# A change to a kernel

A Trainium2 kernel in raw Bass. Each change is traced through the code before it is run; then its result is given, and at the end why.

## The inputs

From the reference program:

~~~python
kernel_name = 'mk_xattn_ffn_d2_seqx_r8_e2f99d'
~~~

The reference program's inputs, by name, type and shape:

~~~text
x: float32 [4, 256, 256]
ctx_2048: float32 [4, 256, 256]
mask_BxS2_if1: int32 [4, 256]
L0_xattn_w_q: float32 [256, 256]
L0_xattn_w_k: float32 [64, 256]
L0_xattn_w_v: float32 [64, 256]
L0_xattn_w_o: float32 [256, 256]
L0_xattn_b_o: float32 [256]
L0_ffn_w1: float32 [704, 256]
L0_ffn_w2: float32 [704, 256]
L0_ffn_w3: float32 [256, 704]
L1_xattn_wq: float32 [256, 2048]
L1_xattn_wk: float32 [256, 512]
L1_xattn_wv: float32 [256, 512]
L1_xattn_wo: float32 [2048, 256]
L1_xattn_wk_ctx: float32 [256, 512]
L1_xattn_wv_ctx: float32 [256, 512]
L1_xattn_q_norm_w: float32 [128]
L1_xattn_k_norm_w: float32 [128]
L1_ffn_expert_wealth: float32 [8]
L1_ffn_conf_W: float32 [8, 256]
L1_ffn_conf_b: float32 [8]
L1_ffn_base_gate: float32 [256, 896]
L1_ffn_base_up: float32 [256, 896]
L1_ffn_base_down: float32 [896, 256]
L1_ffn_gate_A: float32 [8, 256, 64]
L1_ffn_gate_B: float32 [8, 64, 896]
L1_ffn_up_A: float32 [8, 256, 64]
L1_ffn_up_B: float32 [8, 64, 896]
L1_ffn_down_A: float32 [8, 896, 64]
L1_ffn_down_B: float32 [8, 64, 256]
~~~

## The kernel

This version passes the check below. Parts that the changes do not touch are left out, as marked.

~~~python
import numpy as np
import concourse.bass as bass
from concourse import mybir
from contextlib import ExitStack
F32 = mybir.dt.float32
BF16 = mybir.dt.bfloat16
I32 = mybir.dt.int32
ALU = mybir.AluOpType
ACT = mybir.ActivationFunctionType
AX = mybir.AxisListType
ds = bass.ds
P = 128
B, S, D = 4, 256, 256
NT = B * S // P
TB = S // P
# ... lines 16 to 32 left out
MT1 = HID1 // P
# ... lines 34 to 36 left out
class Chain:
    def __init__(self, eng, sem, i, per, start=0):
        self.eng, self.sem, self.i, self.per, self.start, self.k = eng, sem, i, per, start, 0
    def add(self, ins):
        ins.then_inc(self.sem, 1)
        self.k += 1
    def wait(self):
        self.eng.wait_ge(self.sem, self.i * self.per + self.start + self.k)
    def link(self, ins):
        self.add(ins)
        self.wait()
# ... lines 48 to 51 left out
    def done(self, n=None):
        assert self.k == (self.per if n is None else n), f"{self.sem}: the body adds {self.k}"
# ... lines 54 to 57 left out
class Program:
# ... lines 59 to 61 left out
    def sb(self, name, shape, dt=F32, ctx=None):
        return (ctx or self.top).enter_context(self.nc.sbuf_tensor(name, shape, dt))
# ... lines 64 to 68 left out
        if dt == BF16:
            v = v.bitcast(BF16)
        names = "abcd"[:len(shape)]
        return v.rearrange(f"p ({' '.join(names)}) -> p {' '.join(names)}", **dict(zip(names, shape)))
    def ps(self, name, shape, ctx, dt=F32):
# ... lines 74 to 93 stand in the diff
            chain.add(ins)
def split_weights(p, g, chunks, raw):
    def load(n):
        src, hi, lo, view = chunks[n - first]
        g.dma_start(view(raw[:, n % 2, :]), src).then_inc(p.weight_in[n % 2], 16)
        g.dma_start(hi, src).then_inc(p.weight_in[n % 2], 16)
    first, last = p.split, p.split + len(chunks)
    load(first)
    for n in range(first, last):
        src, hi, lo, view = chunks[n - first]
        if n + 1 < last:
# ... lines 105 to 108 left out
        g.tensor_tensor(lo, view(raw[:, n % 2, :]), hi, ALU.subtract).then_inc(p.weight_split, 1)
    g.wait_ge(p.weight_split, last)
    p.split = last
def setup(p):
    nc, a = p.nc, p.a
    p.X = p.sb("X", [P, NT, D])
    p.identf = p.sb("identf", [P, P])
# ... lines 116 to 124 stand in the diff
    p.split = 0
    p.room = p.sb("room", [P, ROOM // 4])
    p.used = 0
    p.CTS = p.carve([2, KD, B * S])
# ... lines 129 to 136 left out
def first_attention(p):
    nc, a = p.nc, p.a
    with ExitStack() as c:
        sb = lambda n, s, dt=F32: p.sb(n, s, dt, c)
# ... lines 141 to 143 left out
        Vaug = sb("Vaug", [P, NT, G0, 32])
# ... lines 145 to 151 left out
        with ExitStack() as c1:
            CT = p.sb("CT", [P, KD, B * S], F32, c1)
            wk = p.sb("wk0", [P, KD, G0 * HD0], F32, c1)
            wv = p.sb("wv0", [P, KD, G0 * HD0], F32, c1)
            mask_i = p.sb("mask_i", [P, NT], I32, c1)
            mask_r = p.sb("mask_r", [1, B * S], I32, c1)
            valid = p.sb("valid", [P, NT], F32, c1)
            pad_row = p.sb("pad_row", [1, B * S], BF16, c1)
# ... lines 160 to 168 stand in the diff
            (s_x, s_wq, s_wo, s_ct, s_wk, s_m, s_eng, s_v, s_k, s_khi, s_kr, s_kout, s_kin, s_rows, s_zero,
             s_valid, s_va, s_dch, s_cts, s_var, s_sd, s_rstd, s_xn, s_tr, s_xT, s_q, s_qhi, s_qr, s_qp, s_qout, s_qinA, s_qinB, s_qinC) = \
                p.sems(c1, "x0 wq0 wo0 ct0 wk0 m0 eng0 v0 k0 khi0 kr0 kout0 kin0 rows0 zero0 valid0 va0 dch0 cts0 "
                           "var0 sd0 rstd0 xn0 tr0 xT0 q0 qhi0 qr0 qp0 qout0 qinA0 qinB0 qinC0")
# ... lines 173 to 177 left out
            with nc.Block() as block:
                @block.sync
                def _(sp):
# ... lines 181 to 193 left out
                    with sp.Fori(0, B) as b:
                        sp.wait_ge(s_qp, b * 2 + 2)
                        sp.dma_start(q_scr[:, :, :, ds(b * S, S)].rearrange("a h p t -> p (a h) t"),
                                     qp[:, :, :, ds(b, 1), :].rearrange("p a h o t -> p (a h) (o t)")).then_inc(s_qout, 16)
# ... lines 198 to 202 left out
                def _(act):
                    act.dma_start(p.X[:, :, :], a["x"].rearrange("(t p) d -> p t d", p=P)).then_inc(s_x, 16)
# ... lines 205 to 208 left out
                    act.wait_ge(s_var, 1)
                    act.activation(rstd[:, 0, :], mv[:, :, 1], ACT.Sqrt, bias=p.eps[:, 0:1]).then_inc(s_sd, 1)
# ... lines 211 to 213 left out
                    def turned(b):
                        act.wait_ge(s_tr, b + 1)
                        act.activation(xT[:, :, :], bank[4][:, :].rearrange("p (k n) -> p k n", k=KD), ACT.Copy).then_inc(s_xT, 1)
                    def body(b, nxt):
                        act.wait_ge(s_q, b + 1)
                        act.activation(qp[:, 0, :, ds(b, 1), :].rearrange("p h o n -> p h (o n)"), bank[5][:, :].rearrange("p (h n) -> p h n", h=2),
                                       ACT.Copy, scale=HD0 ** -0.5).then_inc(s_qhi, 1)
                        if nxt is not None:
# ... lines 222 to 229 left out
                def _(g):
                    g.memset(p.eps[:, 0:1], 1e-5).then_inc(s_eng, 1)
                    g.memset(p.eps[:, 1:2], HD1 * 1e-6).then_inc(s_eng, 1)
                    g.memset(p.eps[:, 2:3], 1e-6).then_inc(s_eng, 1)
# ... lines 234 to 258 left out
                def _(v):
# ... lines 260 to 262 left out
                    for t in range(NT):
                        v.bn_stats(stats[:, t, :], p.X[:, t, :]).then_inc(s_dch, 1)
                    v.wait_ge(s_dch, NT)
                    for t in range(NT):
                        v.bn_aggr(mv[:, t, :], stats[:, t, :]).then_inc(s_var if t == NT - 1 else s_dch, 1)
                    v.memset(Vaug[:, :, :, :], 0.0).then_inc(s_dch, 1)
                    v.wait_ge(s_m, 32)
                    v.tensor_scalar(pad_row[:, :], mask_r[:, :], 0.0, NEG, ALU.is_equal, ALU.mult).then_inc(s_valid, 1)
                    v.tensor_scalar(valid[:, :], mask_i[:, :], 0.0, None, ALU.not_equal).then_inc(s_dch, 1)
                    v.wait_ge(s_sd, 1)
                    v.reciprocal(rstd[:, 1, :], rstd[:, 0, :]).then_inc(s_rstd, 1)
                    for n in range(2):
                        cols = slice(n * 512, (n + 1) * 512)
                        v.wait_ge(s_khi, n + 1)
                        v.tensor_tensor(kr[:, n, :], bank[2 + n][0:64, :], kp[:, 0, cols], ALU.subtract).then_inc(s_kr, 1)
# ... lines 278 to 280 left out
                        v.tensor_tensor(kp[:, 2, cols], kr[:, n, :], kp[:, 1, cols], ALU.subtract).then_inc(s_kr, 1)
                    v.wait_ge(s_dch, 2 * NT + 1)
                    v.wait_ge(s_v, 1)
                    v.tensor_tensor(Vaug[:, :, :, 0:8], bank[0][:, :].rearrange("p (t g d) -> p t g d", t=NT, g=G0),
                                    valid[:, :].rearrange("p (t a b) -> p t a b", a=1, b=1).broadcast_to([P, NT, G0, 8]),
                                    ALU.mult).then_inc(s_va, 1)
                    v.tensor_copy(Vaug[:, :, :, 8:9], valid[:, :].rearrange("p (t a b) -> p t a b", a=1, b=1).broadcast_to([P, NT, G0, 1])).then_inc(s_va, 1)
                    v.wait_ge(s_rstd, 1)
                    def normed(b):
                        for t in range(TB):
                            one = lambda r: r[:, ds(2 * b + t, 1), :].rearrange("p o n -> p (o n)")
                            v.tensor_scalar(p.xn[:, t, :], one(p.X), mv[:, ds(2 * b + t, 1), 0:1].rearrange("p a o -> p (a o)"),
                                            rstd[:, 1, ds(2 * b + t, 1)], ALU.subtract, ALU.mult).then_inc(s_xn, 1)
                    def body(b, nxt):
                        if nxt is not None:
                            v.wait_ge(s_tr, b + 1)
# ... lines 297 to 300 left out
                        v.scalar_tensor_tensor(qr[:, :, :], psq, HD0 ** -0.5, part(0), ALU.mult, ALU.subtract).then_inc(s_qr, 1)
# ... lines 302 to 304 left out
                        v.tensor_tensor(part(2), qr[:, :, :], part(1), ALU.subtract).then_inc(s_qp, 1)
# ... lines 306 to 311 left out
                    v.tensor_tensor(p.CTS[:, 1, :, :], CT[:, :, :], p.CTS[:, 0, :, :], ALU.subtract).then_inc(s_cts, 1)
                @block.tensor
                def _(pe):
# ... lines 315 to 328 left out
                    def turn(b):
                        pe.wait_ge(s_xn, b * TB + TB)
# ... lines 331 to 333 left out
                        mm.then_inc(s_tr, 1)
# ... lines 335 to 346 left out
        with ExitStack() as c2:
# ... lines 348 to 358 left out
            with nc.Block() as block:
# ... lines 360 to 409 left out
                def _(v):
                    def maxima(b, n):
                        h, j = n // HALF, n % HALF
                        for i in range(3):
                            v.wait_ge(s_a, b * 3 * NG + 3 * n + i + 1)
                            if i == 0:
                                v.tensor_reduce(NM[:, :, 0, h, j, :].rearrange("p e q -> p q e"),
                                                bank[3][:, :].rearrange("p (q e n) -> p q e n", q=2, e=2), AX.X, ALU.max, negate=True).then_inc(s_fa, 1)
                            else:
                                v.tensor_reduce(NM[:, :, 1, h, j, i - 1], bank[3 + i][:, :].rearrange("p (e n) -> p e n", e=2),
                                                AX.X, ALU.max, negate=True).then_inc(s_fa, 1)
                    def normalise(b, h, ch):
                        v.wait_ge(s_t, b * 2 + h + 1)
                        for qb in range(TB):
                            T = bank[6 + qb][:, :].rearrange("p (m d) -> p m d", d=32)
                            ch.link(v.reciprocal(rinv[:, qb, :], T[:, :, 8]))
                            v.tensor_tensor(AO[:, qb, h * P:(h + 1) * P].rearrange("p (m d) -> p m d", d=8), T[:, :, 0:8],
                                            rinv[:, qb, :].rearrange("p (m o) -> p m o", o=1).broadcast_to([P, 16, 8]), ALU.mult).then_inc(s_ao, 1)
                    def body(b, nxt):
                        ch = Chain(v, s_dch, b, 4)
                        v.tensor_copy(VS[:, :, :, :, :].rearrange("p h k j d -> p k h (j d)"),
                                      Vaug[:, ds(2 * b, 2), :, :].rearrange("p k (h j) d -> p k h (j d)", h=2)).then_inc(s_vs, 1)
# ... lines 432 to 438 left out
                        v.tensor_tensor(x, bank[7][:, :].rearrange("p (t d) -> p t d", t=TB), x, ALU.add).then_inc(s_xr, 1)
# ... lines 440 to 445 left out
                def _(pe):
                    def maxima(b, n):
# ... lines 448 to 458 left out
                        for pp in range(2):
# ... lines 460 to 464 left out
                            q = Qst[:, h, 2 * j + pp, ds(b, 1), P:S].rearrange("p o n -> p (o n)")
                            pe.matmul(o[:, :], q, Kst[:, :, h, j, ds(b, 1), :].rearrange("p e o n -> p (e o) n"), start=True, stop=False)
# ... lines 467 to 472 left out
                    def scores(b, n):
                        h, j = n // HALF, n % HALF
                        qs = Qst[:, h, 2 * j:2 * j + 2, ds(b, 1), :].rearrange("p j o n -> p (j o) n")
                        for e in range(2):
                            if n >= 1:
                                pe.wait_ge(s_e, b * 3 * NG + 3 * n - 2 + e)
                            pe.matmul(bank[e][:, :], Kst[:, e, h, j, ds(b, 1), 0:P].rearrange("p o n -> p (o n)"), qs, start=True, stop=False)
# ... lines 480 to 484 left out
                        for e in range(2):
                            mm = pe.matmul(bank[2][:, e * S:(e + 1) * S], Kst[:, e, h, j, ds(b, 1), P:S].rearrange("p o n -> p (o n)"),
# ... lines 487 to 522 left out
                    def body(b, nxt):
                        pe.wait_ge(s_ndma, b * 64 + 64)
                        fill = iter(range(NG))
                        def between():
                            if nxt is not None:
# ... lines 528 to 539 left out
                        if nxt is not None:
                            turn_maxima(nxt)
                        output(b)
                    for n in range(NG):
                        maxima(0, n)
# ... lines 545 to 551 stand in the diff
        sb = lambda n, s, dt=F32: p.sb(n, s, dt, c)
        W12 = sb("W12", [P, KD, 2 * HID0], BF16)
        W3 = sb("W3", [P, HT0, D], BF16)
        mean = sb("mean", [P, 3])
        inv = sb("inv", [P, 3])
        w12, w3 = p.w12, p.w3
        with ExitStack() as c1:
            asum = p.sb("asum", [P, 3], F32, c1)
            ones = p.sb("ones", [P, P], F32, c1)
            tot = p.ps("tot", [P, 512], c1)
            (s_d, s_sum, s_tot, s_mean) = p.sems(c1, "d4 sum4 tot4 mean4")
            def ternary(eng, raw, out, m, link):
                link(eng.tensor_scalar(raw, raw, inv[:, m:m + 1], 1.0, ALU.mult, ALU.min))
                link(eng.tensor_scalar(raw, raw, -1.0, MAGIC, ALU.max, ALU.add))
                return eng.tensor_scalar(out, raw, MAGIC, None, ALU.subtract)
            with nc.Block() as block:
                @block.vector
                def _(v):
                    ch = Chain(v, s_d, 0, 0)
                    ch.add(v.memset(ones[:, :], 1.0))
                    for m in range(2):
                        ch.add(v.tensor_reduce(asum[:, m:m + 1], w12[:, :, m * HID0:(m + 1) * HID0], AX.XY, ALU.add, apply_absolute_value=True))
                    ch.add(v.tensor_reduce(asum[:, 2:3], w3[:, :, :], AX.XY, ALU.add, apply_absolute_value=True))
# ... lines 575 to 577 left out
                    ch.link(v.tensor_scalar(mean[:, :], tot[:, 0:3], 1.0 / (D * HID0), 1e-5, ALU.mult, ALU.max))
                    v.reciprocal(inv[:, :], mean[:, :]).then_inc(s_mean, 1)
                    v.wait_ge(s_mean, 1)
                    for m in range(2):
                        cols = slice(m * HID0, (m + 1) * HID0)
                        ch.add(ternary(v, w12[:, :, cols], W12[:, :, cols], m, ch.link))
# ... lines 584 to 591 left out
        hq = sb("hq", [P, TB, D], BF16)
# ... lines 593 to 600 left out
        (s_var, s_sd, s_xn, s_dch, s_hq, s_tr, s_hqT, s_a, s_sa, s_sil, s_h2, s_ht, s_h2T, s_y, s_x, s_tern) = \
            p.sems(c, "var5 sd5 xn5 dch5 hq5 tr5 hqT5 a5 sa5 sil5 h25 ht5 h2T5 y5 x5 tern5")
        with nc.Block() as block:
            @block.gpsimd
            def _(g):
                ch = Chain(g, s_tern, 0, 0)
# ... lines 607 to 621 stand in the diff
                        act.activation(sil[:, t, :], G[t][:, 0:HID0], ACT.Silu, scale=sa[:, 2 * t:2 * t + 1]).then_inc(s_sil, 1)
                    if nxt is not None:
                        turned(nxt)
                    for t in range(TB):
                        act.wait_ge(s_ht, b * TB + t + 1)
# ... lines 627 to 640 stand in the diff
                    ch.link(v.tensor_scalar(am[:, :], am[:, :], 1e-5, None, ALU.max))
                    ch.link(v.reciprocal(qs[:, 0:TB], am[:, :]))
                    ch.link(v.tensor_scalar(qs[:, 0:TB], qs[:, 0:TB], 127.0, None, ALU.mult))
                    ch.link(v.tensor_scalar(qs[:, TB:2 * TB], am[:, :], 1.0 / 127.0, None, ALU.mult))
                    for t in range(TB):
                        ch.add(v.tensor_scalar(q[:, t, :], p.xn[:, t, :], qs[:, t:t + 1], -128.0, ALU.mult, ALU.max))
                    ch.wait()
                    ch.link(v.tensor_scalar(q[:, :, :], q[:, :, :], 127.0, MAGIC, ALU.min, ALU.add))
                    v.tensor_scalar(hq[:, :, :], q[:, :, :], MAGIC, None, ALU.subtract).then_inc(s_hq, 1)
                def scales(b, ch):
                    ch.add(v.tensor_scalar(sa[:, 0:2 * TB:2], qs[:, TB:2 * TB], mean[:, 0:1], None, ALU.mult))
                    v.tensor_scalar(sa[:, 1:2 * TB:2], qs[:, TB:2 * TB], mean[:, 1:2], None, ALU.mult).then_inc(s_sa, 1)
                    v.wait_ge(s_sa, b + 1)
                def body(b, nxt):
# ... lines 655 to 660 stand in the diff
                        ch.add(v.scalar_tensor_tensor(h[:, t, :], U[t][:, 0:HID0], sa[:, 2 * t + 1:2 * t + 2], sil[:, t, :], ALU.mult, ALU.mult))
                    ch.wait()
                    ch.link(v.tensor_reduce(hm[:, 0, :], h[:, :, :], AX.X, ALU.max, apply_absolute_value=True))
                    ch.link(v.tensor_scalar(hm[:, 0, :], hm[:, 0, :], 1e-5, None, ALU.max))
                    ch.link(v.reciprocal(hm[:, 1, :], hm[:, 0, :]))
                    ch.add(v.tensor_scalar(hm[:, 2, :], hm[:, 1, :], 127.0, None, ALU.mult))
                    ch.link(v.tensor_scalar(hm[:, 3, :], hm[:, 0, :], 1.0 / 127.0, mean[:, 2:3], ALU.mult, ALU.mult))
                    for t in range(TB):
                        ch.add(v.tensor_scalar(h[:, t, :], h[:, t, :], hm[:, 2, t:t + 1], -128.0, ALU.mult, ALU.max))
                    ch.wait()
                    ch.link(v.tensor_scalar(h[:, :, :], h[:, :, :], 127.0, MAGIC, ALU.min, ALU.add))
                    for t in range(TB):
                        v.tensor_scalar(h2[:, t, :], h[:, t, :], MAGIC, None, ALU.subtract).then_inc(s_h2, 1)
                    for t in range(TB):
                        v.wait_ge(s_y, b * TB + t + 1)
                        v.scalar_tensor_tensor(xt(b, t), U[t][:, 0:D], hm[:, 3, t:t + 1], xt(b, t), ALU.mult, ALU.add).then_inc(s_x, 1)
                    if nxt is not None:
# ... lines 678 to 683 stand in the diff
            @block.tensor
            def _(pe):
                def turn(b):
                    pe.wait_ge(s_hq, b + 1)
# ... lines 688 to 691 left out
                    mm.then_inc(s_tr, 1)
                def body(b, nxt):
# ... lines 694 to 703 left out
                    if nxt is not None:
# ... lines 705 to 707 left out
                    for t in range(TB):
# ... lines 709 to 714 left out
                        pe.wait_ge(s_h2T, b * TB + t + 1)
                        for k in range(HT0):
                            n = min(P, HID0 - k * P)
                            mm = pe.matmul(U[t][:, 0:D], h2T[0:n, t, k, :], W3[0:n, k, :], start=(k == 0), stop=(k == HT0 - 1))
# ... lines 719 to 726 stand in the diff
    CHUNKS = ("k", "kc", "v", "vc", "q0", "q1", "q2", "q3")
    with ExitStack() as c:
        sb = lambda n, s, dt=F32: p.sb(n, s, dt, c)
        CQ = sb("CQ", [P, TB, HD1])
# ... lines 731 to 735 left out
        R = sb("R", [P, 3, CH])
# ... lines 737 to 744 left out
        bias = sb("bias", [P, 2, 4])
        sm = sb("sm", [P, 2, 4])
        rs = sb("rs", [P, 2, 4])
# ... lines 748 to 754 left out
        with ExitStack() as c1:
            rope = p.sb("rope", [P, TB, 4, 64], F32, c1)
            qkw = p.sb("qkw", [1, 2 * HD1], F32, c1)
            (s_w, s_wr, s_r, s_t, s_m) = p.sems(c1, "w6 wr6 r6 t6 m6")
            with nc.Block() as block:
# ... lines 760 to 770 left out
                def _(v):
# ... lines 772 to 774 left out
                    for w, C_, S_ in ((0, CQ, SQ), (1, CK, SK)):
                        for t in range(TB):
                            v.tensor_tensor(C_[:, t, :], rope[:, t, 0:2, :].rearrange("p a n -> p (a n)"), WR[:, w, :], ALU.mult).then_inc(s_t, 1)
                            v.tensor_tensor(S_[:, t, 0:64], rope[:, t, 2, :], WR[:, w, 64:128], ALU.mult).then_inc(s_t, 1)
                            v.tensor_tensor(S_[:, t, 64:128], rope[:, t, 3, :], WR[:, w, 0:64], ALU.mult).then_inc(s_t, 1)
# ... lines 780 to 783 left out
        NU = KV1 * TB
        KTS = [2 + 1 + u % TB for u in range(NU)]
        EV = sum(KTS)
        FIRST = [sum(KTS[:u]) for u in range(NU)]
        (s_var, s_sd, s_xn, s_dch, s_tr, s_hhi, s_hlo, s_pj, s_sq, s_vhi, s_vev, s_pf, s_rt, s_ro, s_ri, s_rT, s_rhi, s_rlo,
# ... lines 789 to 803 left out
        with nc.Block() as block:
            @block.gpsimd
            def _(g):
# ... lines 807 to 811 left out
                for w in range(2):
                    for t in range(ET1):
                        r0 = (w * ET1 + t) * P
                        chunks.append((a["gu_B"][r0:r0 + P, :], p.WB[:, 0, w, t, :], p.WB[:, 1, w, t, :], lambda r: r[:, 0:HID1]))
# ... lines 816 to 824 stand in the diff
                def project(b):
                    def hi_of(n):
                        t, ch = rsteps[n]
                        act.wait_ge(s_rT, b * NR + n + 1)
                        act.activation(place(t, ch, 0), bank[5 + n % 2][:, :].rearrange("p (h n) -> p h n", h=4), ACT.Copy).then_inc(s_rhi, 1)
                    r = 0
                    for n, (t, ch) in enumerate(steps):
# ... lines 832 to 837 left out
                        for h in range(4):
                            ins = act.activation(junk[:, h, :], bk[:, h * HD1:(h + 1) * HD1], ACT.Square, accum_out=ssq[:, t, h0 + h:h0 + h + 1])
                        ins.then_inc(s_sq, 1)
                        act.wait_ge(s_sq, b * NR + r + 1)
                        if ch[0] == "k":
                            act.activation(rms[:, t, h0:h0 + 4], ssq[:, t, h0:h0 + 4], ACT.Sqrt, bias=p.eps[:, 2:3], scale=1.0 / HD1).then_inc(s_rt, 1)
                        else:
                            act.activation(rms[:, t, h0:h0 + 4], ssq[:, t, h0:h0 + 4], ACT.Sqrt, bias=p.eps[:, 1:2]).then_inc(s_rt, 1)
# ... lines 846 to 850 left out
                def attend(b, nxt):
                    def exps(u, s):
# ... lines 853 to 855 left out
                        act.wait_ge(s_nb, b * 2 * NU + w + 1)
                        for i in range(2):
                            h = 2 * s + i
                            ins = act.activation(Pr[:, u % 2, h, 0:nk], bank[2 * s + i][:, 0:nk], ACT.Exp, bias=bias[:, u % 2, h:h + 1],
                                                 scale=rk[:, t, 2 * KV1 + REP1 * g + h:2 * KV1 + REP1 * g + h + 1], accum_out=sm[:, u % 2, h:h + 1])
                        ins.then_inc(s_e, 1)
# ... lines 862 to 869 left out
                    for u in range(NU):
                        evac(u, 0)
                        evac(u, 1)
                        if u + 1 < NU:
                            exps(u + 1, 0)
                        if u == NU - 1 and nxt is not None:
                            turned(nxt)
                        evac(u, 2)
                        if u + 1 < NU:
                            exps(u + 1, 1)
                        evac(u, 3)
                        g, t = u // TB, u % TB
# ... lines 882 to 903 stand in the diff
                def add_result(b):
                    v.wait_ge(s_y, b + 1)
                    x = p.X[:, ds(2 * b, TB), :]
                    v.tensor_tensor(x, bank[7][:, :].rearrange("p (t d) -> p t d", t=TB), x, ALU.add).then_inc(s_x, 1)
                def project(b, prev, ch_):
                    def lo_of(n):
                        t, ch = rsteps[n]
                        v.wait_ge(s_rhi, b * NR + n + 1)
                        v.tensor_tensor(place(t, ch, 1), bank[5 + n % 2][:, :].rearrange("p (h n) -> p h n", h=4), place(t, ch, 0), ALU.subtract).then_inc(s_rlo, 1)
                    r = nv = 0
                    for n, (t, ch) in enumerate(steps):
                        if ch[0] == "v":
# ... lines 916 to 918 left out
                            v.tensor_tensor(V[:, 1, row, :], bank[1 + n % 4][:, :], V[:, 0, row, :], ALU.subtract).then_inc(s_vev, 1)
# ... lines 920 to 927 left out
                        if ch == "kc":
                            ch_.add(v.tensor_tensor(Rf, bf, full(WR[:, 1, :]), ALU.mult))
                        else:
                            C_, S_ = (CK, SK) if ch == "k" else (CQ, SQ)
                            ch_.add(v.tensor_tensor(Rf, bf, full(C_[:, t, :]), ALU.mult))
                            ch_.add(v.tensor_tensor(R2h[:, :, 0, :], bk[:, :, 1, :], full(S_[:, t, 0:64]), ALU.mult))
                            ch_.add(v.tensor_tensor(R2h[:, :, 1, :], bk[:, :, 0, :], full(S_[:, t, 64:128]), ALU.mult))
                        v.wait_ge(s_rt, b * NR + r + 1)
                        ins = v.reciprocal(rk[:, t, h0:h0 + 4], rms[:, t, h0:h0 + 4])
                        ins.then_inc(s_pf, 1)
                        ch_.wait()
                        if ch == "k":
                            ch_.link(v.tensor_tensor(R[:, r % 3, :], R[:, r % 3, :], R2[:, :], ALU.add))
                        if ch[0] == "k":
                            v.wait_ge(s_pf, b * NR + r + 1)
                            v.tensor_tensor(Rf, Rf, rk[:, t, h0:h0 + 4].rearrange("p (h o) -> p h o", o=1).broadcast_to([P, 4, HD1]), ALU.mult).then_inc(s_ro, 1)
                        else:
                            v.tensor_tensor(R[:, r % 3, :], R[:, r % 3, :], R2[:, :], ALU.add).then_inc(s_ro, 1)
# ... lines 946 to 951 left out
                    if prev is not None:
                        add_result(prev)
                def attend(b, nxt, ch_):
                    def maxima(u, s):
# ... lines 956 to 958 left out
                        v.wait_ge(s_s, b * 2 * NU + w + 1)
                        for i in range(2):
                            ch_.add(v.tensor_reduce(nm[:, u % 2, 2 * s + i:2 * s + i + 1], bank[2 * s + i][:, 0:nk], AX.X, ALU.max, negate=True))
                        ch_.wait()
                        h = 2 * KV1 + REP1 * g + 2 * s
                        v.tensor_tensor(bias[:, u % 2, 2 * s:2 * s + 2], nm[:, u % 2, 2 * s:2 * s + 2], rk[:, t, h:h + 2], ALU.mult).then_inc(s_nb, 1)
                    def norms(u, s):
                        nk = KTS[u] * P
                        v.wait_ge(s_e, b * 2 * NU + 2 * u + s + 3)
                        ch_.link(v.reciprocal(rs[:, u % 2, 2 * s:2 * s + 2], sm[:, u % 2, 2 * s:2 * s + 2]))
                        for h in (2 * s, 2 * s + 1):
                            v.tensor_scalar(Pr[:, u % 2, h, 0:nk], Pr[:, u % 2, h, 0:nk], rs[:, u % 2, h:h + 1], None, ALU.mult).then_inc(s_p, 1)
                    def evac(u, k):
                        i = FIRST[u] + k
                        if k < KTS[u]:
                            v.wait_ge(s_evA, b * EV + i + 1)
                            v.tensor_tensor(PTs[:, 1, i % 4, :], bank[4 + i % 2][:, :], PTs[:, 0, i % 4, :], ALU.subtract).then_inc(s_evD, 1)
# ... lines 976 to 979 left out
                    for u in range(NU):
                        g, t = u // TB, u % TB
                        if u + 1 < NU:
                            maxima(u + 1, 0)
                        evac(u, 0)
                        if u + 1 < NU:
                            maxima(u + 1, 1)
                        evac(u, 1)
                        if u + 1 < NU:
                            norms(u + 1, 0)
                        if u == NU - 1 and nxt is not None:
# ... lines 991 to 993 left out
                        if u + 1 < NU:
                            norms(u + 1, 1)
                        v.wait_ge(s_ohi, b * NU + u + 1)
                        hd = slice(REP1 * g, REP1 * g + REP1)
# ... lines 998 to 1004 stand in the diff
                    if nxt is not None:
                        project(nxt, b, ch_)
                        ch_.done()
                    else:
                        add_result(b)
# ... lines 1010 to 1016 stand in the diff
                rounds(v, body)
            @block.tensor
            def _(pe):
                def turned(b):
                    pe.wait_ge(s_xn, b + 1)
                    for k in range(KD):
                        for t in range(TB):
                            mm = pe.transpose(bank[0][:, k * S + t * P:k * S + (t + 1) * P], p.xn[:, t, k * P:(k + 1) * P], p.identf[:, :])
                    mm.then_inc(s_tr, 1)
# ... lines 1026 to 1034 left out
                def project(b, prev):
# ... lines 1036 to 1044 left out
                    for n, (t, ch) in enumerate(steps):
# ... lines 1046 to 1050 left out
                        if ch[-1] == "c":
                            act_ = lambda part, k: p.CTS[:, part, k, ds(b * S + t * P, P)]
# ... lines 1053 to 1062 left out
                        if prev is not None:
                            if n == 0:
                                pe.wait_ge(s_olo, prev * NU + NU)
# ... lines 1066 to 1077 left out
                def attend(b, nxt):
                    pe.wait_ge(s_rlo, b * NR + NR)
                    pe.wait_ge(s_vev, b * 2 * TB + 2 * TB)
                    def scores(u, s):
                        g, t = u // TB, u % TB
                        nk = KTS[u] * P
                        pe.wait_ge(s_e, b * 2 * NU + 2 * u + s + 1)
# ... lines 1085 to 1091 left out
                    def spread(u, k):
                        i = FIRST[u] + k
                        pe.wait_ge(s_evD, b * EV + i + 1)
                        for h in range(REP1):
                            if k == 0 and h % 2 == 0:
                                pe.wait_ge(s_p, b * 4 * NU + 4 * u + h + 2)
                            mm = pe.transpose(bank[4 + i % 2][:, h * P:(h + 1) * P], Pr[:, u % 2, h, k * P:(k + 1) * P], p.identf[:, :])
                        mm.then_inc(s_kT, 1)
                    def product(u, k):
                        i = FIRST[u] + k
                        if k == 0 and u >= 2:
                            pe.wait_ge(s_olo, b * NU + u - 1)
# ... lines 1104 to 1126 left out
                def body(b, nxt):
# ... lines 1128 to 1130 left out
                    else:
                        pe.wait_ge(s_olo, b * NU + NU)
# ... lines 1133 to 1140 left out
def second_ffn(p):
    nc, a = p.nc, p.a
    with ExitStack() as c:
        sb = lambda n, s, dt=F32: p.sb(n, s, dt, c)
# ... lines 1145 to 1176 left out
        HW = sb("HW", [P, 2, MT1, 2 * S], BF16)
        HS = sb("HS", [P, 2, MT1, S], BF16)
# ... lines 1179 to 1212 left out
        (s_var, s_sd, s_xn, s_dch, s_tr, s_hf, s_hhi, s_hlo, s_lg, s_conf, s_diff, s_ex, s_rt, s_rtT, s_rtc, s_zp, s_zhi, s_zlo,
# ... lines 1214 to 1219 left out
        with nc.Block() as block:
            @block.gpsimd
            def _(g):
# ... lines 1223 to 1226 left out
                chunks.append((rows(a["base_d"], 0, MT1), WD[:, 0], WD[:, 1], some(MT1, D)))
# ... lines 1228 to 1232 left out
            def _(sp):
                with sp.Fori(0, B) as b:
                    sp.wait_ge(s_x, b * TB + TB + 1)
                    sp.dma_start(a["out"].rearrange("(t p) d -> p t d", p=P)[:, ds(b * TB, TB), :], p.X[:, ds(b * TB, TB), :]).then_inc(s_out, 16)
# ... lines 1237 to 1245 stand in the diff
                    act.activation(hf[:, :, :], hp, ACT.Copy).then_inc(s_hf, 1)
                    act.activation(hT[:, 0, :, :], hp, ACT.Copy).then_inc(s_hhi, 1)
                    act.wait_ge(s_lg, b + 1)
                    act.activation(conf[:, :, :], bank[7][:, 0:TB * E1].rearrange("p (t e) -> p t e", t=TB), ACT.Sigmoid).then_inc(s_conf, 1)
# ... lines 1250 to 1254 left out
                def body(b, nxt):
# ... lines 1256 to 1264 left out
                    def base_out(m):
                        act.wait_ge(s_bs, b * MT1 + m + 1)
                        if m >= 2:
                            act.wait_ge(s_ul, b * MT1 + m - 1)
                        act.activation(BS[:, m % 2, :, :], bank[6 + m % 2][:, :].rearrange("p (w n) -> p w n", w=2), ACT.Copy).then_inc(s_bev, 1)
                    def high(m):
                        act.wait_ge(s_hw, b * MT1 + m + 1)
                        act.activation(HW[:, 0, m, :], hw[:, m % 2, :, :].rearrange("p s n -> p (s n)"), ACT.Copy).then_inc(s_hwhi, 1)
                        act.wait_ge(s_hs, b * MT1 + m + 1)
                        act.activation(HS[:, 0, m, :], hs[:, m % 2, :], ACT.Copy).then_inc(s_hshi, 1)
                    base_out(0)
                    for m in range(MT1):
                        if m + 1 < MT1:
                            base_out(m + 1)
                        act.wait_ge(s_gl, b * MT1 + m + 1)
# ... lines 1280 to 1301 stand in the diff
                    v.wait_ge(s_conf, b + 1)
                    row = lambda r: r.rearrange("p (o e) -> p o e", o=1).broadcast_to([P, TB, E1])
                    col = lambda r: r.rearrange("p (t o) -> p t o", o=1).broadcast_to([P, TB, E1])
                    ch.link(v.tensor_tensor(conf[:, :, :], conf[:, :, :], row(worth[:, :]), ALU.mult))
                    for s in range(2):
                        mask = RT[:, :, s * E1:(s + 1) * E1]
                        ch.link(v.tensor_reduce(best[:, s, :], conf[:, :, :], AX.X, ALU.max))
                        ch.link(v.tensor_tensor(eq[:, :, :], conf[:, :, :], col(best[:, s, :]), ALU.is_equal))
                        ch.link(v.tensor_tensor(eq[:, :, :], eq[:, :, :], row(order[:, :]), ALU.mult))
                        ch.link(v.tensor_reduce(best[:, 3, :], eq[:, :, :], AX.X, ALU.min))
                        ch.link(v.tensor_tensor(mask, row(order[:, :]), col(best[:, 3, :]), ALU.is_equal))
                        if s == 0:
                            ch.link(v.scalar_tensor_tensor(conf[:, :, :], mask, -1e38, conf[:, :, :], ALU.mult, ALU.add))
                    v.tensor_tensor(best[:, 2, :], best[:, 1, :], best[:, 0, :], ALU.subtract).then_inc(s_diff, 1)
                    v.wait_ge(s_ex, b + 1)
                    ch.link(v.tensor_scalar(best[:, 3, :], best[:, 2, :], 1.0, None, ALU.add))
                    ch.link(v.reciprocal(RT[:, :, 16], best[:, 3, :]))
                    v.tensor_tensor(RT[:, :, 17], RT[:, :, 16], best[:, 2, :], ALU.mult).then_inc(s_rt, 1)
                def body(b, nxt):
                    ch = Chain(v, s_dch, b, LINKS_D, LINKS_D0)
                    xt = lambda t: p.X[:, ds(2 * b + t, 1), :].rearrange("p o n -> p (o n)")
                    v.wait_ge(s_mk, b * ET1 + ET1)
                    for w in range(2):
                        for i in (2 * w, 2 * w + 1):
                            v.wait_ge(s_zhi, b * 4 + i + 1)
                            tt = slice(2 * (i % 2), 2 * (i % 2) + 2)
                            v.tensor_tensor(z[:, 1, w, tt, :], bank[2 + i][:, :].rearrange("p (t n) -> p t n", t=2), z[:, 0, w, tt, :],
                                            ALU.subtract).then_inc(s_zlo, 1)
                        v.wait_ge(s_zlo, b * 4 + 2 * w + 2)
                        for x in range(2):
                            v.tensor_tensor(zm[:, x, w, :, :].rearrange("p t (s n) -> p t s n", s=2),
                                            z[:, x, w, :, :].rearrange("p t (o n) -> p t o n", o=1).broadcast_to([P, ET1, 2, S]),
                                            MK[:, :, :, :], ALU.mult).then_inc(s_zm, 1)
                    v.wait_ge(s_wrep, b + 1)
                    def adds(m):
                        v.wait_ge(s_bev, b * MT1 + m + 1)
                        for w, dst, s_done in ((0, gl, s_gl), (1, ul, s_ul)):
                            v.wait_ge(s_lo, b * 2 * MT1 + 2 * m + w + 1)
                            v.tensor_tensor(dst[:, m % 2, :].rearrange("p (s n) -> p s n", s=2),
                                            bank[2 + 2 * (m % 2) + w][:, :].rearrange("p (s n) -> p s n", s=2),
                                            BS[:, m % 2, w:w + 1, :].broadcast_to([P, 2, S]), ALU.add).then_inc(s_done, 1)
                    def finish(m):
                        v.wait_ge(s_sil, b * MT1 + m + 1)
                        v.wait_ge(s_ul, b * MT1 + m + 1)
                        hm = hw[:, m % 2, :, :]
                        ch.link(v.tensor_tensor(hm.rearrange("p s n -> p (s n)"), sil[:, m % 2, :], ul[:, m % 2, :], ALU.mult))
                        v.tensor_tensor(hm, hm, wrep[:, :, :], ALU.mult).then_inc(s_hw, 1)
                        v.wait_ge(s_hw, b * MT1 + m + 1)
                        v.tensor_tensor(hs[:, m % 2, :], hm[:, 0, :], hm[:, 1, :], ALU.add).then_inc(s_hs, 1)
                        v.wait_ge(s_hwhi, b * MT1 + m + 1)
                        v.tensor_tensor(HW[:, 1, m, :], hm.rearrange("p s n -> p (s n)"), HW[:, 0, m, :], ALU.subtract).then_inc(s_hwlo, 1)
                        v.wait_ge(s_hshi, b * MT1 + m + 1)
                        v.tensor_tensor(HS[:, 1, m, :], hs[:, m % 2, :], HS[:, 0, m, :], ALU.subtract).then_inc(s_hslo, 1)
                        v.wait_ge(s_hslo, b * MT1 + m + 1)
                    for m in range(MT1):
                        adds(m)
# ... lines 1358 to 1364 stand in the diff
                    for t in range(ET1):
                        v.wait_ge(s_yp, b * ET1 + t + 1)
                        ch.link(v.tensor_tensor(yt[:, t, :, :], bank[2 + t][:, :].rearrange("p (s n) -> p s n", s=2), MK[:, t, :, :], ALU.mult))
                        v.tensor_tensor(ys[:, t, :], yt[:, t, 0, :], yt[:, t, 1, :], ALU.add).then_inc(s_ys, 1)
                        v.wait_ge(s_yhi, b * ET1 + t + 1)
                        v.tensor_tensor(YS[:, 1, t, :], ys[:, t, :], YS[:, 0, t, :], ALU.subtract).then_inc(s_ylo, 1)
                    for t in range(TB):
                        v.wait_ge(s_y, b * TB + t + 1)
                        v.tensor_tensor(xt(t), bank[t][:, 0:D], xt(t), ALU.add).then_inc(s_x, 1)
                    if nxt is not None:
# ... lines 1375 to 1381 stand in the diff
            @block.tensor
            def _(pe):
                def turn(b):
                    pe.wait_ge(s_xn, b + 1)
                    for k in range(KD):
                        for t in range(TB):
                            mm = pe.transpose(bank[6][:, k * S + t * P:k * S + (t + 1) * P], p.xn[:, t, k * P:(k + 1) * P], p.identf[:, :])
                    mm.then_inc(s_tr, 1)
# ... lines 1390 to 1413 left out
                def base(b, m):
                    if m >= 2:
                        pe.wait_ge(s_bev, b * MT1 + m - 1)
# ... lines 1417 to 1421 left out
                def experts(b, m):
                    for w in range(2):
                        if m >= 2:
                            pe.wait_ge((s_gl, s_ul)[w], b * MT1 + m - 1)
# ... lines 1426 to 1431 left out
                def body(b, nxt):
# ... lines 1433 to 1446 left out
                    for m in range(MT1):
                        experts(b, m)
                        if m + 2 < MT1:
                            base(b, m + 2)
                    if nxt is not None:
                        pe.wait_ge(s_bev, b * MT1 + MT1)
# ... lines 1453 to 1455 left out
                    for m in range(MT1):
                        pe.wait_ge(s_hslo, b * MT1 + m + 1)
# ... lines 1458 to 1460 left out
                    if nxt is not None:
# ... lines 1462 to 1542 left out
~~~

## The check

Each version is built for the chip and then run in the instruction-level simulator with its race detector on. The run must end, and the outputs must be finite and agree with the reference within bounds. A version can fail by a data race, a semaphore race, a deadlock, NaN or inf, wrong values, a read of memory that it has not written, or a refusal by the build. The simulator fills memory that was never written with NaN and refuses most reads of bytes that still belong to an earlier tile.

## Change 1, to the kernel above

~~~diff
--- before.py
+++ after.py
@@ -74,20 +74,26 @@
         return ctx.enter_context(self.nc.psum_tensor(name, shape, dt))
     def sems(self, ctx, names):
         return [ctx.enter_context(self.nc.semaphore(n)) for n in names.split()]
-def layernorm(v, x, stats, mv, xn, rs, ln_var, ln_sd, chain, ready, it):
-    for t in range(TB):
-        chain.add(v.bn_stats(stats[:, t, :], x(t)))
+def norm_stats(p, v, chain, ln_var, ln_sd):
+    for t in range(NT):
+        chain.add(v.bn_stats(p.ln_stats[:, t, :], p.X[:, t, :]))
     chain.pause()
-    for t in range(TB):
-        last = v.bn_aggr(mv[:, t, :], stats[:, t, :])
-        if t == TB - 1:
+    for t in range(NT):
+        last = v.bn_aggr(p.ln_mv[:, t, :], p.ln_stats[:, t, :])
+        if t == NT - 1:
             last.then_inc(ln_var, 1)
         else:
             chain.add(last)
-    v.wait_ge(ln_sd, it + 1)
-    chain.link(v.reciprocal(rs[:, TB:2 * TB], rs[:, 0:TB]))
+    v.wait_ge(ln_sd, 1)
+    chain.link(v.reciprocal(p.ln_rs[:, 1, :], p.ln_rs[:, 0, :]))
+def norm_roots(p, act, ln_var, ln_sd):
+    act.wait_ge(ln_var, 1)
+    act.activation(p.ln_rs[:, 0, :], p.ln_mv[:, :, 1], ACT.Sqrt, bias=p.eps[:, 0:1]).then_inc(ln_sd, 1)
+def normalise(p, v, b, chain, ready):
     for t in range(TB):
-        ins = v.tensor_scalar(xn[:, t, :], x(t), mv[:, t, 0:1], rs[:, TB + t:TB + t + 1], ALU.subtract, ALU.mult)
+        tile = ds(TB * b + t, 1)
+        flat = lambda r: r.rearrange("p o n -> p (o n)")
+        ins = v.tensor_scalar(p.xn[:, t, :], flat(p.X[:, tile, :]), flat(p.ln_mv[:, tile, 0:1]), p.ln_rs[:, 1, tile], ALU.subtract, ALU.mult)
         if t == TB - 1:
             ins.then_inc(ready, 1)
         else:
@@ -116,9 +122,9 @@
     p.identb = p.sb("identb", [P, P], BF16)
     p.eps = p.sb("eps", [P, 3])
     p.ones1 = p.sb("ones1", [1, P])
-    p.ln_stats = p.sb("ln_stats", [P, TB, 6])
-    p.ln_mv = p.sb("ln_mv", [P, TB, 2])
-    p.ln_rs = p.sb("ln_rs", [P, 2 * TB])
+    p.ln_stats = p.sb("ln_stats", [P, NT, 6])
+    p.ln_mv = p.sb("ln_mv", [P, NT, 2])
+    p.ln_rs = p.sb("ln_rs", [P, 2, NT])
     p.xn = p.sb("xn", [P, TB, D])
     p.weight_in = p.sems(p.top, "weight_in0 weight_in1")
     (p.weight_split,) = p.sems(p.top, "weight_split")
@@ -160,9 +166,7 @@
             one_row = p.sb("one_row", [1, B * S], BF16, c1)
             kp = p.sb("kp", [G0 * HD0, NPART, B * S], BF16, c1)
             kr = p.sb("kr", [G0 * HD0, 2, 512], F32, c1)
-            stats = p.sb("stats0", [P, NT, 6], F32, c1)
-            mv = p.sb("mv0", [P, NT, 2], F32, c1)
-            rstd = p.sb("rstd0", [P, 2, NT], F32, c1)
+            stats, mv, rstd = p.ln_stats, p.ln_mv, p.ln_rs
             xT = p.sb("xT", [P, KD, S], F32, c1)
             qp = p.sb("qp", [P, NPART, 2, B, S], BF16, c1)
             qr = p.sb("qr", [P, 2, S], F32, c1)
@@ -545,7 +549,7 @@
                     turn_maxima(0)
                     pe.sem_inc(s_pv, 1)
                     rounds(pe, body)
-LINKS_B0, LINKS_B = 14, 25
+LINKS_B0, LINKS_B = 26, 20
 def first_ffn(p):
     nc, a = p.nc, p.a
     with ExitStack() as c:
@@ -607,15 +611,10 @@
                 ch.link(ternary(g, w3, W3[:, :, :], 2, ch.link))
             @block.scalar
             def _(act):
-                def front(b):
-                    act.wait_ge(s_var, b + 1)
-                    act.activation(p.ln_rs[:, 0:TB], p.ln_mv[:, :, 1], ACT.Sqrt, bias=p.eps[:, 0:1]).then_inc(s_sd, 1)
                 def turned(b):
                     act.wait_ge(s_tr, b + 1)
                     act.activation(hqT[:, :, :], G[1][:, 0:256].bitcast(BF16).rearrange("p (k n) -> p k n", k=KD), ACT.Copy).then_inc(s_hqT, 1)
                 def body(b, nxt):
-                    if nxt is not None:
-                        front(nxt)
                     act.wait_ge(s_sa, b + 1)
                     for t in range(TB):
                         act.wait_ge(s_a, b * TB + t + 1)
@@ -627,14 +626,14 @@
                         src = G[t][:, 0:HT0 * 64].bitcast(BF16).rearrange("p (k n) -> p k n", n=P)
                         act.activation(h2T[:, t, 0:HT0 - 1, :], src[:, 0:HT0 - 1, :], ACT.Copy)
                         act.activation(h2T[0:64, t, HT0 - 1, :], src[0:64, HT0 - 1, :], ACT.Copy).then_inc(s_h2T, 1)
-                front(0)
+                norm_roots(p, act, s_var, s_sd)
                 turned(0)
                 rounds(act, body)
             @block.vector
             def _(v):
                 xt = lambda b, t: p.X[:, ds(2 * b + t, 1), :].rearrange("p o n -> p (o n)")
                 def front(b, ch):
-                    layernorm(v, lambda t: xt(b, t), p.ln_stats, p.ln_mv, p.xn, p.ln_rs, s_var, s_sd, ch, s_xn, b)
+                    normalise(p, v, b, ch, s_xn)
                     v.wait_ge(s_xn, b + 1)
                     ch.wait()
                     ch.link(v.tensor_reduce(am[:, :], p.xn[:, :, :], AX.X, ALU.max, apply_absolute_value=True))
@@ -655,6 +654,7 @@
                     ch = Chain(v, s_dch, b, LINKS_B, LINKS_B0)
                     scales(b, ch)
                     if nxt is not None:
+                        v.wait_ge(s_tr, b + 1)
                         front(nxt, ch)
                     for t in range(TB):
                         v.wait_ge(s_sil, b * TB + t + 1)
@@ -678,6 +678,7 @@
                         ch.done()
                 v.sem_inc(s_x, 1)
                 first = Chain(v, s_dch, 0, LINKS_B0)
+                norm_stats(p, v, first, s_var, s_sd)
                 front(0, first)
                 first.done()
                 rounds(v, body)
@@ -719,8 +720,8 @@
                         mm.then_inc(s_y, 1)
                 turn(0)
                 rounds(pe, body)
-LINKS_C0, LINKS_C = 40, 88
-LINKS_D0, LINKS_D = 20, 31
+LINKS_C0, LINKS_C = 52, 83
+LINKS_D0, LINKS_D = 32, 26
 def second_attention(p):
     nc, a = p.nc, p.a
     NH = H1 + 2 * KV1
@@ -816,9 +817,6 @@
                 split_weights(p, g, chunks, raw)
             @block.scalar
             def _(act):
-                def normed(b):
-                    act.wait_ge(s_var, b + 1)
-                    act.activation(p.ln_rs[:, 0:TB], p.ln_mv[:, :, 1], ACT.Sqrt, bias=p.eps[:, 0:1]).then_inc(s_sd, 1)
                 def turned(b):
                     act.wait_ge(s_tr, b + 1)
                     act.activation(hT[:, 0, :, :], bank[0][:, :].rearrange("p (k n) -> p k n", k=KD), ACT.Copy).then_inc(s_hhi, 1)
@@ -882,22 +880,17 @@
                         act.wait_ge(s_pvk, b * EV + FIRST[u] + KTS[u] + 4)
                         act.activation(OT[:, 0, REP1 * g:REP1 * g + REP1, t * P:(t + 1) * P],
                                        bank[6 + u % 2][:, :].rearrange("p (h n) -> p h n", h=4), ACT.Copy).then_inc(s_ohi, 1)
-                        if u == NU - 2 and nxt is not None:
-                            normed(nxt)
                 def body(b, nxt):
                     attend(b, nxt)
                     if nxt is not None:
                         project(nxt)
                 act.sem_inc(s_e, 2)
-                normed(0)
+                norm_roots(p, act, s_var, s_sd)
                 turned(0)
                 project(0)
                 rounds(act, body)
             @block.vector
             def _(v):
-                xt = lambda b, t: p.X[:, ds(2 * b + t, 1), :].rearrange("p o n -> p (o n)")
-                def normed(b, ch_):
-                    layernorm(v, lambda t: xt(b, t), p.ln_stats, p.ln_mv, p.xn, p.ln_rs, s_var, s_sd, ch_, s_xn, b)
                 def turned(b):
                     v.wait_ge(s_hhi, b + 1)
                     v.tensor_tensor(hT[:, 1, :, :], bank[0][:, :].rearrange("p (k n) -> p k n", k=KD), hT[:, 0, :, :], ALU.subtract).then_inc(s_hlo, 1)
@@ -998,7 +991,7 @@
                         v.tensor_tensor(OT[:, 1, hd, t * P:(t + 1) * P], bank[6 + u % 2][:, :].rearrange("p (h n) -> p h n", h=4),
                                         OT[:, 0, hd, t * P:(t + 1) * P], ALU.subtract).then_inc(s_olo, 1)
                         if u == NU - 2 and nxt is not None:
-                            normed(nxt, ch_)
+                            normalise(p, v, nxt, ch_, s_xn)
                 def body(b, nxt):
                     ch_ = Chain(v, s_dch, b, LINKS_C, LINKS_C0)
                     attend(b, nxt, ch_)
@@ -1010,7 +1003,8 @@
                 v.sem_inc(s_evD, 2)
                 v.sem_inc(s_x, 1)
                 first = Chain(v, s_dch, 0, LINKS_C0)
-                normed(0, first)
+                norm_stats(p, v, first, s_var, s_sd)
+                normalise(p, v, 0, first, s_xn)
                 turned(0)
                 project(0, None, first)
                 first.done()
@@ -1237,9 +1231,6 @@
                 sp.wait_ge(s_out, 16 * B)
             @block.scalar
             def _(act):
-                def normed(b):
-                    act.wait_ge(s_var, b + 1)
-                    act.activation(p.ln_rs[:, 0:TB], p.ln_mv[:, :, 1], ACT.Sqrt, bias=p.eps[:, 0:1]).then_inc(s_sd, 1)
                 def route(b):
                     act.wait_ge(s_tr, b + 1)
                     hp = bank[6][:, :].rearrange("p (k n) -> p k n", k=KD)
@@ -1280,22 +1271,17 @@
                         act.activation(sil[:, m % 2, :], gl[:, m % 2, :], ACT.Silu).then_inc(s_sil, 1)
                         if m >= 1:
                             high(m - 1)
-                        if m == MT1 - 2 and nxt is not None:
-                            normed(nxt)
                     high(MT1 - 1)
                     if nxt is not None:
                         route(nxt)
                     for t in range(ET1):
                         act.wait_ge(s_ys, b * ET1 + t + 1)
                         act.activation(YS[:, 0, t, :], ys[:, t, :], ACT.Copy).then_inc(s_yhi, 1)
-                normed(0)
+                norm_roots(p, act, s_var, s_sd)
                 route(0)
                 rounds(act, body)
             @block.vector
             def _(v):
-                def normed(b, ch):
-                    xt = lambda t: p.X[:, ds(2 * b + t, 1), :].rearrange("p o n -> p (o n)")
-                    layernorm(v, xt, p.ln_stats, p.ln_mv, p.xn, p.ln_rs, s_var, s_sd, ch, s_xn, b)
                 def route(b, ch):
                     v.wait_ge(s_hhi, b + 1)
                     v.tensor_tensor(hT[:, 1, :, :], bank[6][:, :].rearrange("p (k n) -> p k n", k=KD), hT[:, 0, :, :], ALU.subtract).then_inc(s_hlo, 1)
@@ -1358,7 +1344,7 @@
                         if m >= 1:
                             finish(m - 1)
                         if m == MT1 - 2 and nxt is not None:
-                            normed(nxt, ch)
+                            normalise(p, v, nxt, ch, s_xn)
                     finish(MT1 - 1)
                     if nxt is not None:
                         route(nxt, ch)
@@ -1375,7 +1361,8 @@
                         ch.done()
                 v.sem_inc(s_x, 1)
                 first = Chain(v, s_dch, 0, LINKS_D0)
-                normed(0, first)
+                norm_stats(p, v, first, s_var, s_sd)
+                normalise(p, v, 0, first, s_xn)
                 route(0, first)
                 first.done()
                 rounds(v, body)
~~~

### Trace

1. Hunks in order.
 - `layernorm` becomes `norm_stats` (8 tiles, once), `norm_roots` (ACT, once) and `normalise` (2 tiles per round).
 - `setup` widens `p.ln_stats`, `p.ln_mv` and `p.ln_rs` to NT = 8.
 - First attention aliases `stats, mv, rstd` to those tiles.
 - First FFN: LINKS_B0/B become 26/20, ACT `front` goes, the DVE gains `v.wait_ge(s_tr, b + 1)`, and the prologue gains `norm_stats`.
 - Second attention: 52/83, both `normed` functions go, `normalise` stands at u == NU-2.
 - Second FFN: 32/26, the same at m == MT1-2.

2. Do the chain counts hold? In the old first-FFN prologue `front` has, after the norm, 5 links, 2 adds and 1 link, which is 8. LINKS_B0 = 14 leaves 6 for `layernorm`. Its visible adds are 2 stats, 1 aggr, 1 reciprocal and 1 normalise, so 5. `pause` (body left out) therefore accounts for 1. The old body confirms it: 1 (scales) + 14 + 2 + 5 + 2 + 1 = 25.
 New `norm_stats` is 8 + 1 + 7 + 1 = 17 and `normalise` is 1. The prologue is 17 + 1 + 8 = 26, as declared. The body is 1 + 9 + 2 + 5 + 3 = 20, as declared. The other sections change by the same +12 and -5: 40 to 52, 88 to 83, 20 to 32, 31 to 26. Waits at `i * per + start + k` stay exact, so `done()` does not assert.

3. The statistics themselves. Eight `bn_stats` write `p.ln_stats[:, t, :]`, then `pause`, then eight `bn_aggr`. Seven aggregates go to the chain; t = 7 goes to `ln_var`. ACT waits `ln_var` at 1 and reads all eight variances. Are tiles 0 to 6 complete then? The Trainium skill's TensorE page gives VectorE as strict FIFO, so the last aggregate's completion follows the earlier ones. The DVE then waits `ln_sd` at 1 and links the reciprocal. That link covers the seven chained aggregates, and `ln_sd` covers the eighth through ACT. So `ln_mv` and `ln_rs[:, 1, :]` are settled before any `normalise`.

4. Are statistics taken early still right at round 3? `normalise` for nxt reads X tiles 2·nxt and 2·nxt+1. Body b writes only `xt(b, t)` or `p.X[:, ds(2 * b, TB), :]`. In second attention `add_result(prev)` runs inside `project(nxt, b, ...)`, and prev is b. Tiles 6 and 7 are unwritten until round 3 has used them. Values match the old per-round ones.

5. At a section's start the last batch of X is now read at once, while formerly only tiles 0 and 1 were. Tiles 6 and 7 were written by the DVE at the end of the previous section. The previous section's Block closes first, and before first FFN's and second attention's main blocks stands a whole further Block with DVE work (`ch.link(...)` in one, `s_t` increments in the other). For second FFN the lines between are left out; Block exit has to order the engines, since tiles of the closed ExitStack are reused. No unordered read is visible.

6. Operands. `tile = ds(TB * b + t, 1)`: `flat(p.ln_mv[:, tile, 0:1])` is [P,1,1] turned to [P,1]; `p.ln_rs[:, 1, tile]` is [P,1]; `flat(p.X[:, tile, :])` is [P,256]. Both pointer scalars are F32, which meets the same-dtype rule on the skill's VectorE page. b is an integer in the prologue (tiles 0, 1), a loop expression mid-way, with nxt = 3 last (tiles 6, 7). No index leaves the eight.

7. First FFN, the removed s_sd wait. It used to imply that ACT had passed `turned(b)`, hence `s_tr` at b+1, hence that the PE had read hq. Does anything replace it? `front(nxt, ch)` rewrites hq; the new `v.wait_ge(s_tr, b + 1)` stands before it, and `turn(b)` increments `s_tr` after the transposes of that round. At b = 0 it needs 1, from `turn(0)`, which needs `s_hq` at 1 from the prologue. At b = 2 it needs 3, from `turn(2)` issued in PE body 1; the DVE has by then supplied `s_hq` at 3 in its own body 1. No cycle. p.xn in this section is read only by the DVE, whose q operations were waited by the chain. ACT's sil writes are still held by `act.wait_ge(s_sa, b + 1)`, which follows the previous round's h products.

8. Second attention: xn is read by PE `turned(b)`. Is the overwrite by `normalise(nxt)` ordered? For b = 0 the DVE ran `turned(0)` with `v.wait_ge(s_hhi, b + 1)`; ACT raises s_hhi only after `act.wait_ge(s_tr, b + 1)`. In later rounds the DVE's `s_s` and `s_rhi` waits follow PE work issued after those transposes, and the skill says matmuls complete in program order. So the transposes are finished.
 The transposes for nxt write bank 0, formerly read by `exps(NU-1, 0)` and `maxima(NU-1, 0)`. Both precede s_xn: the DVE waits `s_ohi` at b*NU+u+1 before `normalise`, and ACT issues those exps before that s_ohi. The dropped sqrt came right after that s_ohi, so it ordered nothing more for the DVE.

9. The reverse direction there: ACT no longer waits s_var at u = NU-2. Its remaining u = NU-1 work is the same evacuation that other units do without such a wait, and the guards in `evac` are left out. `turned(nxt)` waits s_tr, which goes back through s_xn to the DVE's current point, so the hT overwrite is still after the DVE's reads.

10. Second FFN: `route(b)` on the DVE waits s_hhi, which follows s_tr, so xn is free at m = MT1-2. ACT's Silu into `sil[:, m % 2]` is held by s_gl for m, and the DVE raises it in `adds(m)` after `finish(m-2)`. Bank 6 for the next turn is held by `pe.wait_ge(s_bev, b * MT1 + MT1)`. The removed ACT wait carried nothing unique.

11. Aliasing in first attention: shapes equal the removed `stats0`, `mv0`, `rstd0`. Reuse by the next section starts with the DVE's bn_stats, and ACT's rewrite of `ln_rs[:, 0, :]` waits for that section's s_var, after the DVE's old reciprocal. Top-level growth is 144 + 48 + 48 = 240 bytes per partition, while first attention gives back 320. The full total cannot be formed.

12. Leftover names: `xt` and `normed` vanish in second attention; `add_result` spells out its own X slice. The nested `normalise(b, h, ch)` of first attention is local and does not shadow the module's function elsewhere. Each s_var and s_sd now gets one increment, and every printed wait on them asks for 1.

13. Weighing: no fault is found. The riskiest access is the rewrite of hq and xn for nxt without the per-round ACT handshake; `v.wait_ge(s_tr, b + 1)` closes it in first FFN and `v.wait_ge(s_hhi, b + 1)` in the two later sections. Residual doubt lies in the left-out lines and the small space growth. The forecast is a pass.

Verdict before the run: it passes the check (chance of passing: 88 in 100).

### Result

The version passed the check.

## Why change 1 passed

A near version failed with a data race:

~~~text
RaceCondition: Single-core race (core 0)
WRITE(hq) without proper synchronization with prior op READ(hq) which is PE instruction #738, but this WRITE is only synchronized with PE instructions through #737.
Prior Instruction I-2253 :  PE Matmult wait:S[hq5]>=1 out=[dt.bfloat16@G1_set:[[2048, 128], [1, 128]]] in=[dt.bfloat16@identb_set:[[128, 128], [1, 128]], dt.bfloat16@hq_set:[[512, 128], [1, 128]]] start_tensor_calc=True stop_tensor_calc=True is_transpose=True tile_size=(128, 128) tile_position=(0, 0) 
[cut]
~~~

From that version to this one:

~~~diff
--- before.py
+++ after.py
@@ -655,4 +655,5 @@
                     scales(b, ch)
                     if nxt is not None:
+                        v.wait_ge(s_tr, b + 1)
                         front(nxt, ch)
                     for t in range(TB):
~~~

The weak place is the first FFN's `hq`. The DVE writes it at the end of `front`, in `v.tensor_scalar(hq[:, :, :], q[:, :, :], MAGIC, None, ALU.subtract)`, and the PE transposes it in `turn(b)`, ending in `mm.then_inc(s_tr, 1)`.

Before the change, ACT's body ran `front(nxt)` first, after the previous `turned(b)` had waited on `s_tr`. The DVE's per-round `v.wait_ge(s_sd, it + 1)` inside `layernorm` therefore carried the PE's transposes to the DVE. The change takes one square root per section, so that per-round path is gone.

`v.wait_ge(s_tr, b + 1)` before `front(nxt, ch)` replaces it: the last transpose of round b raises `s_tr` to b + 1, and only then may `hq` be overwritten.

The near version differs by that one line alone. Its message names a WRITE of `hq` against a PE transpose reading `hq` after `S[hq5]>=1`, so the round-0 transposes. The write was ordered only with PE instructions through #737, while the read is #738. The rule, from the message, is that a write must be ordered after every earlier read of the same bytes. `scales` supplies no such order, since it waits only on the DVE's own `s_sa`.

The trace in hindsight. Step 7 decided it: it names the removed `s_sd` path, the rewrite of `hq` and the added `s_tr` wait, with right values at b = 0 and b = 2. The near run confirms that the wait is needed.

Recounted: 17 + 1 + 8 = 26 and 1 + 9 + 2 + 5 + 3 = 20 hold, as do the shifts of +12 and -5, and 240 bytes of growth against 320 given back.



Steps 5 and 9 rested partly on left-out lines, and step 2 inferred the body of `pause` from the old constants, 14 and 25. The pass settles the doubt about space, and those about X at section starts and about `evac` for the simulator only; a chip was not run.

To carry over. When a per-round handshake is hoisted out of a loop, list every buffer whose reuse it ordered through a third engine, and find for each a remaining or added wait that covers the last read before the next write.
